# A change to a kernel

A Trainium2 kernel in Tile. Each change is traced through the code before it is run; then its result is given, and at the end why.

## The inputs

The reference program's inputs, by name, type and shape:

~~~text
x: float32 [4, 512, 256]
ctx_768: float32 [4, 512, 192]
L0_attn_conv_w: float32 [256, 1, 4]
L0_attn_conv_b: float32 [256]
L0_attn_qk_w: float32 [512, 256]
L0_attn_v_w: float32 [512, 256]
L0_attn_g_w: float32 [512, 256]
L0_attn_g_b: float32 [512]
L0_attn_o_w: float32 [256, 512]
L0_attn_ln_g: float32 [256]
L0_attn_ln_b: float32 [256]
L0_attn_freqs: float32 [16, 32]
L0_attn_gamma: float32 [16, 1, 1]
L0_xattn_Wq: float32 [256, 256]
L0_xattn_bq: float32 [256]
L0_xattn_Wk: float32 [192, 256]
L0_xattn_bk: float32 [256]
L0_xattn_Wv: float32 [192, 256]
L0_xattn_bv: float32 [256]
L0_xattn_Wo: float32 [256, 256]
L0_xattn_bo: float32 [256]
L0_ffn_gate_w: float32 [12, 256]
L0_ffn_expert_bias: float32 [12]
L0_ffn_w1: float32 [8, 512, 256]
L0_ffn_w2: float32 [8, 256, 512]
L1_attn_W_f: float32 [768, 256]
L1_attn_b_f: float32 [768]
L1_attn_W_down: float32 [256, 384]
L1_xattn_W_d2v: float32 [256, 192]
L1_xattn_b_d2v: float32 [256]
L1_xattn_W_img: float32 [256, 256]
L1_xattn_b_img: float32 [256]
L1_xattn_W_txt: float32 [256, 256]
L1_xattn_b_txt: float32 [256]
L1_xattn_W_att0: float32 [128, 256]
L1_xattn_b_att0: float32 [128]
L1_xattn_W_att1: float32 [128, 256]
L1_xattn_b_att1: float32 [128]
L1_xattn_W_f1: float32 [1024, 512]
L1_xattn_b_f1: float32 [1024]
L1_xattn_W_f2: float32 [256, 1024]
L1_xattn_b_f2: float32 [256]
L1_ffn_w_gate: float32 [8, 256]
L1_ffn_w_in: float32 [8, 1024, 256]
L1_ffn_w_out: float32 [8, 256, 1024]
~~~

## The kernel

This version passes the check below. Parts that the changes do not touch are left out, as marked.

~~~python
import math
from contextlib import ExitStack
import concourse.bass as bass
import concourse.tile as tile
from concourse import bass_isa, mybir
from concourse._compat import with_exitstack
from concourse.masks import make_identity
F32 = mybir.dt.float32
F32R = mybir.dt.float32r
BF16 = mybir.dt.bfloat16
I32 = mybir.dt.int32
AF = mybir.ActivationFunctionType
ALU = mybir.AluOpType
AX = mybir.AxisListType
PSUM = bass.MemoryType.PSUM
P = 128
NB = 4
T = 512
D = 256
N = NB * T
QT = T // P
NT = N // P
DC = D // P
EPS = 1e-5
PI_A = 6.28125
PI_B = 0.0019340515136718750
PI_C = 1.25566566566703841e-06
TWO_PI_INV = 0.15915494309189535
MAGIC = 12582912.0
FLT_MAX = 3.4028234663852886e38
CLAMP = 10000.0
class Kernel:
    def __init__(self, ctx, tc, a, out):
        self.ctx, self.tc, self.nc, self.a, self.out = ctx, tc, tc.nc, a, out
        nc = self.nc
        self.const = ctx.enter_context(tc.tile_pool(name="const", bufs=1))
        self.keep = ctx.enter_context(tc.tile_pool(name="keep", bufs=1))
        self.h_pool = ctx.enter_context(tc.tile_pool(name="h", bufs=2))
        self.small = ctx.enter_context(tc.tile_pool(name="small", bufs=4))
        self.open_psum()
        ctx.callback(self.close_psum)
        self.risks = self.keep.tile([P, 4 * NB], F32, name="risks")
        self.fine = self.keep.tile([P, NB], F32, name="fine")
        self.x = self.keep.tile([P, NT, D], F32, name="x_sb")
        for b in range(NB):
            nc.sync.dma_start(
                self.x[:, self.tiles(b), :],
                a["x"][b * T : (b + 1) * T, :].rearrange("(i p) d -> p i d", p=P),
            )
        self.ht = self.keep.tile([P, DC, N], F32, name="ht")
        self.ident = self.const.tile([P, P], F32, name="ident")
        make_identity(nc, self.ident)
        self.ones = self.const.tile([P, P], F32, name="ones_pp")
        nc.gpsimd.memset(self.ones, 1.0)
        self.magic = self.const.tile([P, 1], F32, name="magic")
        nc.gpsimd.memset(self.magic, MAGIC)
        self.by_head = self.const.tile([P, 4, 16], F32, name="by_head")
        self.spread = self.const.tile([16, 4, P], F32, name="spread")
# ... lines 59 to 75 left out
        self.sum_row = self.const.tile([P, 4, 16], F32, name="sum_row")
# ... lines 77 to 86 left out
        self.iota12 = self.const.tile([P, 12], F32, name="iota12")
        nc.gpsimd.iota(
            self.iota12, pattern=[[1, 12]], base=0, channel_multiplier=0, allow_small_or_imprecise_dtypes=True
        )
        self.iota12_up = self.const.tile([P, 12], F32, name="iota12_up")
        nc.vector.tensor_scalar_add(self.iota12_up, self.iota12, 64.0)
    def open_psum(self):
        self.psum = ExitStack()
        self.ps1 = self.psum.enter_context(self.tc.tile_pool(name="ps1", bufs=4, space=PSUM))
        self.ps2 = self.psum.enter_context(self.tc.tile_pool(name="ps2", bufs=2, space=PSUM))
    def close_psum(self):
        self.psum.close()
    @staticmethod
    def tiles(b):
        return slice(b * QT, (b + 1) * QT)
    @staticmethod
    def cols(b):
        return slice(b * T, (b + 1) * T)
    def load(self, pool, name, shape=None, src=None, eng=None):
        src = self.a[name] if src is None else src
        t = pool.tile(list(shape or src.shape), F32, name=f"{name}_sb")
        (eng or self.nc.sync).dma_start(t, src)
        return t
    def load_rows(self, pool, name, p=P):
        src = self.a[name]
        n, f = src.shape
        t = pool.tile([p, n // p, f], F32, name=f"{name}_sb")
        self.nc.sync.dma_start(t, src.rearrange("(c p) f -> p c f", p=p))
        return t
    def load_all(self, pool, name):
        src = self.a[name]
        t = pool.tile([P, src.shape[1]], F32, name=f"{name}_sb")
        self.nc.sync.dma_start(t, src.to_broadcast([P, src.shape[1]]))
        return t
    def bank(self, name):
        return self.ps1.tile([P, 512], F32, tag="bank", name=name)
    def pair(self, name):
        return self.ps2.tile([P, 2, 512], F32, tag="pair", name=name)
    def rstd(self, var, n):
        nc = self.nc
        v = self.small.tile([P, n], F32, tag="ln_v", name="ln_v")
        nc.vector.tensor_scalar_add(v, var, EPS)
        s = self.small.tile([P, n], F32, tag="ln_s", name="ln_s")
        nc.scalar.activation(s, v, AF.Sqrt)
        y = self.small.tile([P, n], F32, tag="ln_y", name="ln_y")
        nc.vector.reciprocal(y, s)
        u = self.small.tile([P, n], F32, tag="ln_u", name="ln_u")
# ... lines 134 to 136 left out
        r = self.small.tile([P, n], F32, tag="ln_r", name="ln_r")
        nc.vector.tensor_mul(r, y, u)
        return r
    def normed(self, dst, srcs):
        nc, n = self.nc, len(srcs)
        st = self.small.tile([P, n, nc.vector.BN_STATS_DIM], F32, tag="ln_st", name="ln_st")
        mv = self.small.tile([P, n, nc.vector.BN_AGGR_DIM], F32, tag="ln_mv", name="ln_mv")
        for i, s in enumerate(srcs):
            nc.vector.bn_stats(st[:, i, :], s)
            nc.vector.bn_aggr(mv[:, i, :], st[:, i, :])
        r = self.rstd(mv[:, :, 1], n)
        for i, s in enumerate(srcs):
            nc.vector.tensor_scalar(dst[:, i, :], s, mv[:, i, 0:1], r[:, i : i + 1], ALU.subtract, ALU.mult)
    def layer_norm(self, b):
        h = self.h_pool.tile([P, QT, D], F32, tag="h", name=f"h_{b}")
        self.normed(h, [self.x[:, t, :] for t in range(NT)[self.tiles(b)]])
        return h
    def turned(self, h, dst):
        nc = self.nc
        for c in range(DC):
            ps = self.bank("turn")
            for i in range(QT):
                nc.tensor.transpose(ps[:, i * P : (i + 1) * P], h[:, i, c * P : (c + 1) * P], self.ident)
            if c % 2:
                nc.scalar.copy(dst(c), ps)
            else:
                nc.vector.tensor_copy(dst(c), ps)
    def product(self, out, pairs):
        for i, (lhs_t, rhs) in enumerate(pairs):
            self.nc.tensor.matmul(out, lhs_t, rhs, start=(i == 0), stop=(i == len(pairs) - 1))
def l0_attn(k):
    nc, tc, a = k.nc, k.tc, k.a
    with tc.tile_pool(name="l0a_w", bufs=1) as wp, tc.tile_pool(name="l0a", bufs=2) as wk:
# ... lines 170 to 175 left out
        one_row = wp.tile([P, T], F32, name="one_row")
        nc.gpsimd.memset(one_row, 1.0)
        time = wp.tile([P, T], F32, name="time")
        nc.gpsimd.iota(time, pattern=[[1, T]], base=0, channel_multiplier=0, allow_small_or_imprecise_dtypes=True)
        cos = wp.tile([P, 4, T], F32, name="cos")
        for m in range(4):
            ang = wk.tile([P, T], F32, tag="t0", name=f"ang_{m}")
            nc.vector.tensor_scalar_mul(ang, time, freqs[:, m : m + 1])
            turns = wk.tile([P, T], F32, tag="t1", name=f"turns_{m}")
# ... lines 185 to 191 left out
        dec = wp.tile([16, 2, T], F32, name="dec")
        power = wp.tile([16, 10], F32, name="power")
# ... lines 194 to 201 left out
        decay = wp.tile([P, 4, 2, T], F32, name="decay")
# ... lines 203 to 207 left out
        for b in range(NB):
            h = k.layer_norm(b)
            hp = wk.tile([P, DC, T + 3], F32, tag="hp", name=f"hp_{b}")
            nc.gpsimd.memset(hp[:, :, 0:3], 0.0)
            k.turned(h, lambda c: hp[:, c, 3:])
            xc = wk.tile([P, DC, T], F32, tag="xc", name=f"xc_{b}")
# ... lines 214 to 221 left out
            q = wk.tile([P, 4, T + 1], F32, tag="q", name=f"q_{b}")
            nc.gpsimd.memset(q[:, :, 0:1], 0.0)
            vgd = wk.tile([P, 4, T], F32, tag="vgd", name=f"vgd_{b}")
            sq = wk.tile([P, 4, T], F32, tag="sq", name=f"sq_{b}", bufs=1)
            for m in range(4):
# ... lines 227 to 234 left out
                g = wk.tile([P, T], F32, tag="t0", name=f"g_{b}_{m}")
# ... lines 236 to 240 left out
            rn = wk.tile([16, T], F32, tag="rn", name=f"rn_{b}")
# ... lines 242 to 244 left out
            o = wk.tile([P, 4, T], F32, tag="o", name=f"o_{b}")
            for m in range(4):
# ... lines 247 to 249 left out
                term = wk.tile([P, T], F32, tag="t1", name=f"term_{b}_{m}")
                nc.gpsimd.tensor_add(term, q[:, m, 0:T], cos[:, m, :])
                nc.vector.tensor_mul(term, term, vgd[:, m, :])
                mem = wk.tile([P, T], F32, tag="t2", name=f"mem_{b}_{m}")
                nc.vector.tensor_tensor_scan(mem, one_row, term, 0.0, ALU.mult, ALU.add)
                qr = wk.tile([P, T], F32, tag="t3", name=f"qr_{b}_{m}")
# ... lines 256 to 261 left out
            y = wk.tile([P, QT, D], F32, tag="y", name=f"y_{b}")
# ... lines 263 to 268 left out
def l0_xattn_clamped(k):
    nc, tc = k.nc, k.tc
    with (
        tc.tile_pool(name="l0x_w", bufs=1) as wp,
        tc.tile_pool(name="l0x", bufs=2) as wk,
        tc.tile_pool(name="l0x_s", bufs=6) as sp,
    ):
        w_q, w_o = k.load_rows(wp, "Wq"), k.load_rows(wp, "Wo")
        w_k, w_v = k.load_rows(wp, "Wk", 96), k.load_rows(wp, "Wv", 96)
        b_q, b_k = k.load(wp, "bq"), k.load(wp, "bk")
        b_v, b_o = k.load_all(wp, "bv"), k.load_all(wp, "bo")
        quarters = [slice(32 * r, 32 * r + 32) for r in range(4)]
        mean_w = wp.tile([P, 1], F32, name="mean_w")
        nc.gpsimd.memset(mean_w, 1.0 / T)
        att = wp.tile([P, 4, N], F32, name="att")
        mean_v = wp.tile([P, NB * 4], F32, name="mean_v")
        nans = wp.tile([P, 2 * NB * 4], F32, name="nans")
        for b in range(NB):
# ... lines 287 to 291 left out
            ctx = wk.tile([96, 2, T], F32, tag="ctx", name=f"ctx_{b}")
            nc.sync.dma_start(ctx, k.a["ctxT"][:, k.cols(b)].rearrange("(c p) t -> p c t", p=96))
            qt = wk.tile([P, 4, T], F32, tag="qt", name=f"qt_{b}")
            kt = wk.tile([P, 4, T], F32, tag="kt", name=f"kt_{b}")
            for m in range(4):
# ... lines 297 to 303 left out
                for j, t in enumerate((qt, kt)):
                    is_nan = wk.tile([P, T], F32, tag="is_nan", name=f"is_nan_{b}_{m}_{j}")
# ... lines 306 to 308 left out
            v = wk.tile([P, QT, 16, 32], F32, tag="v", name=f"v_{b}")
# ... lines 310 to 326 left out
            for m in range(4):
                av = k.bank(f"av_{b}_{m}")
                for i in range(QT):
                    tag, cut = f"{b}_{m}_{i}", slice(i * P, (i + 1) * P)
                    top = sp.tile([P, 4], F32, tag="top", name=f"top_{tag}")
                    e = wk.tile([P, 4, T], F32, tag="e", name=f"e_{tag}")
# ... lines 333 to 343 left out
                    et = wk.tile([P, 4, QT, P], F32, tag="et", name=f"et_{tag}")
# ... lines 345 to 360 left out
            rs = wk.tile([16, T], F32, tag="rs", name=f"rs_{b}")
# ... lines 362 to 366 left out
        bad = k.small.tile([P, 1], F32, tag="bad", name="bad")
        nc.vector.tensor_reduce(bad, nans, AX.X, ALU.max)
        bad_all = k.small.tile([P, 1], F32, tag="bad", name="bad_all")
        nc.gpsimd.partition_all_reduce(bad_all, bad, P, bass_isa.ReduceOp.max)
        mask = k.small.tile([P, 1], I32, tag="mask", name="mask")
        nc.vector.tensor_copy(mask, bad_all)
        for b in range(NB):
            for m in range(4):
# ... lines 375 to 378 left out
                )
            for i2 in range(0, QT, 2):
                ps = k.bank(f"xo_{b}_{i2}").rearrange("p (i d) -> p i d", d=D)
                for i in range(2):
                    at = b * T + (i2 + i) * P
                    k.product(ps[:, i, :], [(att[:, m, at : at + P], w_o[:, m, :]) for m in range(4)])
                t = b * QT + i2
                nc.vector.tensor_add(k.x[:, t : t + 2, :], k.x[:, t : t + 2, :], ps)
def l0_xattn(k):
    nc, tc = k.nc, k.tc
    k.close_psum()
    with ExitStack() as es:
        pool = lambda n, bufs, **kw: es.enter_context(tc.tile_pool(name=n, bufs=bufs, **kw))
        wp, wk, sp = pool("l0x_w", 1), pool("l0x", 2), pool("l0x_s", 3)
        ps_misc, ps_s = pool("l0x_misc", 2, space=PSUM), pool("l0x_score", 3, space=PSUM)
        dram = pool("l0x_d", 3, space=bass.MemoryType.DRAM)
        def bank(name):
            return ps_misc.tile([P, 512], F32, tag="bank", name=name)
        w_o, w_v = k.load_rows(wp, "Wo"), k.load_rows(wp, "Wv", 96)
        b_o = k.load_all(wp, "bo")
        w, bias = {}, {}
        for n, p, scale in (("k", 96, 1.0), ("q", P, 0.25)):
            w[n] = wp.tile([p, 2, 256], F32, name=f"w_{n}")
            wide = wk.tile([P, 2, T], F32, tag="e", name=f"wide_{n}", bufs=12)[:p]
            nc.sync.dma_start(wide, k.a[f"W{n}"].rearrange("(c p) f -> p c f", p=p))
            nc.gpsimd.tensor_scalar_mul(
                w[n].rearrange("p c (h d) -> p c h d", d=16),
                wide.rearrange("p c (h d) -> p c h d", d=32)[:, :, :, :16],
                scale,
            )
            bias[n] = wp.tile([P, 2], F32, name=f"b_{n}")
            src = k.a[f"b{n}"].rearrange("(r d) m -> r d m", d=32)
            for m in range(4):
                at = 64 * (m % 2)
                nc.gpsimd.dma_start(bias[n][at : at + 64, m // 2 : m // 2 + 1], src[:, :16, m])
            nc.gpsimd.tensor_scalar_mul(bias[n], bias[n], scale)
        v_bias = wp.tile([P, 4], F32, name="v_bias")
        nc.gpsimd.memset(v_bias, 0.0)
# ... lines 417 to 419 left out
        v_wide = wk.tile([P, 4, P], F32, tag="v_wide", name="v_wide", bufs=1)
        nc.vector.tensor_copy(v_wide, v_bias[:, :, None].to_broadcast([P, 4, P]))
        ps = bank("v_bias")
        k.product(ps[:, :D], [(v_wide[:, m, :], w_o[:, m, :]) for m in range(4)])
        nc.vector.tensor_add(b_o, b_o, ps[:, :D])
        weighed = [wp.tile([P, QT, 4, 32], F32, name=f"weighed_{j}") for j in range(2)]
        for t in weighed:
            nc.gpsimd.memset(t, 0.0)
        atts, ctxs, vs, fars, sides, es_of, tops_of_unit = {}, {}, {}, {}, {}, {}, {}
        def tokens(b):
            h = k.layer_norm(b)
            for c in range(DC):
                ps = bank("turn")
                for i in range(QT):
                    nc.tensor.transpose(ps[:, i * P : (i + 1) * P], h[:, i, c * P : (c + 1) * P], k.ident)
                nc.scalar.copy(k.ht[:, c, k.cols(b)], ps)
            xb = k.x[:, k.tiles(b), :]
            nc.gpsimd.tensor_add(xb, xb, b_o[:, None, :].to_broadcast([P, QT, D]))
        def values(b):
            ctx = ctxs[b] = wk.tile([96, 2, T], F32, tag="ctx", name=f"ctx_{b}")
            nc.sync.dma_start(ctx, k.a["ctxT"][:, k.cols(b)].rearrange("(c p) t -> p c t", p=96))
            v = vs[b] = wk.tile([P, QT, 16, 16], F32, tag="v", name=f"v_{b}")
            for j2 in range(0, QT, 2):
                ps = bank(f"v_{b}_{j2}").rearrange("p (i d) -> p i d", d=D)
                for j in range(2):
                    at = (j2 + j) * P
                    k.product(ps[:, j, :], [(ctx[:, c, at : at + P], w_v[:, c, :]) for c in range(2)])
                nc.scalar.copy(v[:, j2 : j2 + 2].rearrange("p i h d -> p i (h d)"), ps)
        def split(b, mc, n):
            cut = slice(mc * P, (mc + 1) * P)
            moving = ctxs[b] if n == "k" else k.ht[:, :, k.cols(b)]
            ps = bank(f"{n}_{b}_{mc}")
            k.product(ps, [(w[n][:, c, cut], moving[:, c, :]) for c in range(2)])
            two = wk.tile([P, 2, T], F32R, tag=f"two_{n}", name=f"two_{n}_{b}_{mc}")
            one = bias[n][:, mc : mc + 1]
            nc.scalar.activation(two[:, 0, :], ps, AF.Identity, bias=one)
            nc.vector.scalar_tensor_tensor(
                two[:, 1, :], ps, one, two[:, 0, :].bitcast(F32), ALU.add, ALU.subtract
            )
            far = dram.tile([2, 16, 8, T], F32, tag=f"far_{n}", name=f"far_{n}_{b}_{mc}")
            for j in range(2):
                nc.sync.dma_start(far[j].rearrange("d h t -> h d t"), two[:, j, :].bitcast(F32))
            fars[n, b, mc] = far
        def gather(b, mc):
            far_k, far_q = fars["k", b, mc], fars["q", b, mc]
            key = wk.tile([P, 4, T], F32R, tag="key", name=f"key_{b}_{mc}")
            query = wk.tile([P, 4, T], F32R, tag="query", name=f"query_{b}_{mc}")
            for h in range(2):
                for r in range(2):
                    at = 64 * h + 32 * r
                    nc.sync.dma_start(
                        key[at : at + 32].bitcast(F32), far_k[:, :, h::2, :].rearrange("s d h t -> (s d) h t")
                    )
                    nc.sync.dma_start(
                        query[at : at + 32].bitcast(F32),
                        far_q[r : r + 1, :, h::2, :].to_broadcast([2, 16, 4, T]),
                    )
            sides[b, mc] = key, query
        def exponents(u, p, j):
            b, m = divmod(u, 4)
            key, query = sides[b, m // 2]
            pair = 2 * (m % 2) + p
            if (p, j) == (0, 0):
                tops_of_unit[u] = sp.tile([P, QT, 4], F32, tag="tops", name=f"tops_{u}")
            ps = ps_s.tile([P, 2, T], F32, tag="score", name=f"score_{u}_{p}_{j}")
            for i in range(2):
                rows = slice(64 * i, 64 * i + 64)
                nc.tensor.matmul(
                    ps[:, i, :], key[rows, pair, j * P : (j + 1) * P], query[rows, pair, :], start=True, stop=True
                )
            top = tops_of_unit[u][:, j, 2 * p : 2 * p + 2]
            nc.vector.tensor_reduce(top, ps, AX.X, ALU.max, negate=True)
            e = es_of[u, p, j] = wk.tile([P, 2, T], F32, tag="e", name=f"e_{u}_{p}_{j}", bufs=12)
            for i in range(2):
                nc.scalar.activation(e[:, i, :], ps[:, i, :], AF.Exp, bias=top[:, i : i + 1])
        def weigh(u):
            b, m = divmod(u, 4)
            tops = tops_of_unit[u]
            greatest(k, k.risks[:, u : u + 1], tops.rearrange("p j h -> p (j h)"))
            low = sp.tile([P, 4], F32, tag="low", name=f"low_{u}")
            nc.vector.tensor_reduce(low, tops.rearrange("p j h -> p h j"), AX.X, ALU.min)
            ps = bank(f"low_{u}")
            nc.tensor.transpose(ps[:4, :P], low, k.ident)
            least = sp.tile([4, 1], F32, tag="least", name=f"least_{u}")
            nc.vector.tensor_reduce(least, ps[:4, :P], AX.X, ALU.min)
            diag = sp.tile([4, 4], F32, tag="diag", name=f"diag_{u}")
            nc.vector.tensor_scalar_mul(diag, k.ident[:4, :4], least)
            k.product(ps[:, P : P + 4], [(k.ones[:4, :], diag)])
            behind = sp.tile([P, QT, 4], F32, tag="behind", name=f"behind_{u}")
            nc.vector.tensor_sub(behind, ps[:, None, P : P + 4].to_broadcast([P, QT, 4]), tops)
            wt = weighed[u % 2]
            nc.scalar.activation(wt[:, :, :, 16], behind, AF.Exp)
            nc.gpsimd.tensor_mul(
                wt[:, :, :, 0:16],
                vs[b][:, :, 4 * m : 4 * m + 4, :],
                wt[:, :, :, 16:17].to_broadcast([P, QT, 4, 16]),
            )
        avs = {}
        def gather_values(u, js):
            b, m = divmod(u, 4)
            if js[0] == 0:
                avs[u] = bank(f"av_{u}")
            for j in js:
                for h in range(4):
                    nc.tensor.matmul(
                        avs[u][32 * h : 32 * h + 32, :],
                        weighed[u % 2][:, j, h, :],
                        es_of[u, h // 2, j][:, h % 2, :],
                        start=(j == 0),
                        stop=(j == QT - 1),
                    )
            if js[-1] == QT - 1:
                nc.scalar.copy(atts[b][:, m, :], avs[u])
        def share(b):
            att = atts[b]
            far = dram.tile([4, 4, T], F32, tag="far_sum", name=f"far_sum_{b}")
            nc.sync.dma_start(far, att[16:P:32])
            inverse = sp.tile([P, 64], F32, tag="inverse", name=f"inverse_{b}")
            flat = "a b (c t) -> (a b c) t"
            nc.sync.dma_start(inverse, far.rearrange(flat, t=64))
            fine = sp.tile([P, 64], F32, tag="fine", name=f"fine_{b}")
            nc.vector.tensor_scalar(fine, inverse, 1e-20, None, ALU.is_gt)
            nc.vector.tensor_reduce(k.fine[:, b : b + 1], fine, AX.X, ALU.min)
            nc.vector.tensor_scalar_max(inverse, inverse, 1e-30)
            nc.vector.reciprocal(inverse, inverse)
            back = dram.tile([4, 4, T], F32, tag="far_inverse", name=f"far_inverse_{b}")
            nc.sync.dma_start(back.rearrange(flat, t=64), inverse)
            shares = wk.tile([P, 4, T], F32, tag="shares", name=f"shares_{b}", bufs=1)
            for r in range(4):
                nc.sync.dma_start(
                    shares[32 * r : 32 * r + 32], back[r : r + 1].to_broadcast([32, 4, T])
                )
            nc.gpsimd.tensor_mul(att, att, shares)
        def project(b, i2):
            att = atts[b]
            ps = bank(f"xo_{b}_{i2}").rearrange("p (i d) -> p i d", d=D)
            for i in range(2):
                at = (i2 + i) * P
                k.product(ps[:, i, :], [(att[:, m, at : at + P], w_o[:, m, :]) for m in range(4)])
            t = b * QT + i2
            nc.vector.tensor_add(k.x[:, t : t + 2, :], k.x[:, t : t + 2, :], ps)
        values(0)
        split(0, 0, "k")
        tokens(0)
        split(0, 0, "q")
        gather(0, 0)
        split(0, 1, "k")
        split(0, 1, "q")
        gather(0, 1)
        units = 4 * NB
        for u in range(units + 1):
            b, m = divmod(u, 4)
            if m == 0 and b < NB:
                atts[b] = wk.tile([P, 4, T], F32, tag="att", name=f"att_{b}")
            then = {n: [] for n in range(8)}
            if u:
                then[1].append(lambda: weigh(u - 1))
                then[3].append(lambda: gather_values(u - 1, (0, 1)))
                then[5].append(lambda: gather_values(u - 1, (2, 3)))
                if m == 0:
                    then[5].append(lambda: share(b - 1))
            if 1 <= b < NB and m == 2:
                then[0].append(lambda: project(b - 1, 0))
                then[2].append(lambda: project(b - 1, 2))
            if b + 1 < NB:
                if m == 0:
                    then[2].append(lambda: values(b + 1))
                    then[6].append(lambda: tokens(b + 1))
                elif m == 1:
                    then[2].append(lambda: split(b + 1, 0, "k"))
                    then[4].append(lambda: split(b + 1, 0, "q"))
                elif m == 2:
                    then[0].append(lambda: gather(b + 1, 0))
                    then[4].append(lambda: split(b + 1, 1, "k"))
                    then[6].append(lambda: split(b + 1, 1, "q"))
            if m == 0 and 1 <= b < NB:
                then[0].append(lambda: gather(b, 1))
            for n in range(8):
                if u < units:
                    exponents(u, n // 4, n % 4)
                for step in then[n]:
                    step()
        for i2 in (0, 2):
            project(NB - 1, i2)
    k.open_psum()
def top_two(k, lg, n):
    nc, small = k.nc, k.small
    wide = [P, QT, n]
    def spread(t):
        return t[:, :, None].to_broadcast(wide)
    iota = k.iota12[:, None, :n].to_broadcast(wide)
    iota_up = k.iota12_up[:, None, :n].to_broadcast(wide)
    left = lg
    tops, picks = [], []
    for which in range(2):
        top = small.tile([P, QT], F32, tag=f"top{which}", name=f"top{which}")
        nc.vector.tensor_reduce(top, left, AX.X, ALU.max)
        at = small.tile(wide, F32, tag="tt_at", name="tt_at")
        nc.vector.tensor_tensor(at, left, spread(top), ALU.is_equal)
        nc.vector.scalar_tensor_tensor(at, at, -64.0, iota_up, ALU.mult, ALU.add)
        first = small.tile([P, QT], F32, tag="tt_first", name="tt_first")
        nc.vector.tensor_reduce(first, at, AX.X, ALU.min)
        pick = small.tile(wide, F32, tag=f"pick{which}", name=f"pick{which}")
        nc.vector.tensor_tensor(pick, iota, spread(first), ALU.is_equal)
        if which == 0:
            cap = small.tile(wide, F32, tag="tt_cap", name="tt_cap")
            nc.vector.tensor_scalar(cap, pick, -2.0, 1.0, ALU.mult, ALU.add)
            left = small.tile(wide, F32, tag="tt_left", name="tt_left")
            nc.vector.scalar_tensor_tensor(left, cap, FLT_MAX, lg, ALU.mult, ALU.min)
        tops.append(top)
        picks.append(pick)
    gap = small.tile([P, QT], F32, tag="tt_gap", name="tt_gap")
    nc.vector.tensor_sub(gap, tops[0], tops[1])
    share = small.tile([P, 2, QT], F32, tag="tt_share", name="tt_share")
    for which, sign in enumerate((1.0, -1.0)):
        nc.scalar.activation(share[:, which, :], gap, AF.Sigmoid, scale=sign)
        nc.vector.tensor_mul(picks[which], picks[which], spread(share[:, which, :]))
    w = small.tile(wide, F32, tag="tt_w", name="tt_w", bufs=NB)
    nc.vector.tensor_add(w, picks[0], picks[1])
    return w
def gate(k, b, ht, w_gate, bias, n):
    nc = k.nc
    ps = k.bank(f"gate_{b}")[:, : QT * n].rearrange("p (i e) -> p i e", e=n)
    for i in range(QT):
        at = b * T + i * P
        k.product(ps[:, i, :], [(ht[:, c, at : at + P], w_gate[:, c, :]) for c in range(DC)])
    lg = k.small.tile([P, QT, n], F32, tag="lg", name=f"lg_{b}")
    if bias is None:
        nc.vector.tensor_copy(lg, ps)
    else:
        nc.vector.tensor_add(lg, ps, bias[:, None, :].to_broadcast([P, QT, n]))
    return top_two(k, lg, n)
def l0_ffn(k):
    nc, tc = k.nc, k.tc
    with tc.tile_pool(name="l0f_w", bufs=1) as wp, tc.tile_pool(name="l0f", bufs=2) as wk:
        w_gate, b_gate = k.load_rows(wp, "gate_wT"), k.load_all(wp, "gate_b")
        gates = []
        for b in range(NB):
# ... lines 658 to 661 left out
            zero = k.small.tile([P, QT], F32, tag="zero", name=f"zero_{b}")
# ... lines 663 to 666 left out
        for e in range(8):
            w1 = wk.tile([P, DC, 512], F32, tag="w1", name=f"w1_{e}")
            nc.sync.dma_start(w1, k.a["w1T"][e].rearrange("(c p) f -> p c f", p=P))
            w2 = wk.tile([P, 4, D], F32, tag="w2", name=f"w2_{e}")
            nc.sync.dma_start(w2, k.a["w2T"][e].rearrange("(c p) f -> p c f", p=P))
            for b in range(NB):
                act = wk.tile([P, 4, T], F32, tag="act", name=f"act_{e}_{b}")
# ... lines 674 to 682 left out
def l1_attn(k):
    nc, tc = k.nc, k.tc
    with tc.tile_pool(name="l1a_w", bufs=1) as wp, tc.tile_pool(name="l1a", bufs=2) as wk:
        w_f, w_down = k.load_rows(wp, "W_fT"), k.load_rows(wp, "W_downT")
        b_f = k.load(wp, "b_f")
        neg_b = wp.tile([P, 6], F32, name="neg_b")
        nc.vector.tensor_scalar_mul(neg_b, b_f, -1.0)
        for b in range(NB):
            h = k.layer_norm(b)
            k.turned(h, lambda c: k.ht[:, c, k.cols(b)])
            state = wk.tile([P, 3, T], F32, tag="state", name=f"state_{b}")
            for m in range(3):
# ... lines 695 to 698 left out
                z = wk.tile([P, T], F32, tag="z", name=f"z_{b}_{m}")
                nc.scalar.activation(z, ps[:, 0, :], AF.Sigmoid, bias=b_f[:, m : m + 1])
                fade = wk.tile([P, T], F32, tag="fade", name=f"fade_{b}_{m}")
                nc.scalar.activation(fade, ps[:, 0, :], AF.Sigmoid, bias=neg_b[:, m : m + 1], scale=-1.0)
                g = wk.tile([P, T], F32, tag="g", name=f"g1_{b}_{m}")
                nc.scalar.activation(g, ps[:, 1, :], AF.Sigmoid, bias=b_f[:, 3 + m : 4 + m])
                up = wk.tile([P, T], F32, tag="up", name=f"up_{b}_{m}")
# ... lines 706 to 714 left out
class Ternary:
    def __init__(self, k, pool, tmp, name, p=P):
# ... lines 717 to 719 left out
        w = tmp.tile([p, c, fo], F32, tag="w", name=f"{name}_sb")
        nc.sync.dma_start(w, k.a[name].rearrange("(c p) f -> p c f", p=p))
        total = k.small.tile([p, 1], F32, tag="w_sum", name=f"{name}_sum")
        nc.vector.tensor_reduce(total, w, AX.XY, ALU.add, apply_absolute_value=True)
        ps = k.bank(f"{name}_total")
        k.product(ps[:, 0:1], [(k.ones[:p, :], total)])
        self.scale = pool.tile([P, 1], F32, name=f"{name}_scale")
        nc.vector.tensor_scalar(self.scale, ps[:, 0:1], 1.0 / (fi * fo), 1e-5, ALU.mult, ALU.max)
        half = k.small.tile([P, 2], F32, tag="w_half", name=f"{name}_half")
        nc.vector.tensor_scalar_mul(half[:, 0:1], self.scale, 0.5)
        nc.vector.tensor_scalar_mul(half[:, 1:2], self.scale, -0.5)
        low = tmp.tile([p, c, fo], BF16, tag="low", name=f"{name}_low")
        nc.vector.tensor_scalar(low, w, half[:p, 1:2], None, ALU.is_lt)
        self.q = pool.tile([p, c, fo], BF16, name=f"{name}_q")
        flat = "p c f -> p (c f)"
# ... lines 735 to 737 left out
class Steps:
    def __init__(self, k, tops, pool, name):
        nc = k.nc
        self.k = k
        one = k.small.tile([P, 1], F32, tag="st_one", name=f"{name}_one")
        nc.vector.tensor_reduce(one, tops, AX.X, ALU.max)
        top = k.small.tile([P, 1], F32, tag="st_top", name=f"{name}_top")
        nc.gpsimd.partition_all_reduce(top, one, P, bass_isa.ReduceOp.max)
        self.step = pool.tile([P, 1], F32, name=f"{name}_step")
        nc.vector.tensor_scalar(self.step, top, 1e-8, 1.0 / 127.0, ALU.max, ALU.mult)
        self.inverse = pool.tile([P, 1], F32, name=f"{name}_inverse")
        nc.vector.reciprocal(self.inverse, self.step)
    def quantize(self, dst, src, tmp, on_act=False):
        nc, p = self.k.nc, src.shape[0]
        t = tmp.tile(list(src.shape), F32, tag="q_tmp", name="q_tmp")
        if on_act:
            nc.scalar.activation(t, src, AF.Identity, scale=self.inverse[:p], bias=self.k.magic[:p])
        else:
            nc.vector.tensor_scalar(t, src, self.inverse[:p], MAGIC, ALU.mult, ALU.add)
        nc.vector.tensor_scalar_sub(dst, t, MAGIC)
    def scale_with(self, weight, pool, name):
        s = pool.tile([P, 1], F32, name=name)
        self.k.nc.vector.tensor_mul(s, weight.scale, self.step)
        return s
def greatest(k, dst, src):
    k.nc.vector.tensor_reduce(dst, src, AX.X, ALU.max, apply_absolute_value=True)
def l1_images(k):
    nc, tc = k.nc, k.tc
    late = k.late = k.ctx.enter_context(tc.tile_pool(name="late", bufs=1))
    with tc.tile_pool(name="l1i_w", bufs=2) as tw:
# ... lines 768 to 773 left out
    k.img_mean = late.tile([P, DC, NB], F32, name="img_mean")
    k.q_cat = late.tile([P, DC, N], BF16, name="q_cat")
    k.folded = late.tile([P, DC, 8, D], F32, name="folded")
    k.keys = ExitStack()
    kp = k.keys.enter_context(tc.tile_pool(name="keys", bufs=1))
    k.key_t = [kp.tile([P, N], F32, name=f"key_t{n}") for n in range(2)]
    k.key = [kp.tile([P, NT, P], F32, name=f"key{n}") for n in range(2)]
    with tc.tile_pool(name="l1i", bufs=1) as wp, tc.tile_pool(name="l1i_t", bufs=2) as wk:
# ... lines 782 to 784 left out
        tops = wp.tile([P, 2 * NB], F32, name="ctx_tops")
        nc.vector.memset(tops, 0.0)
        ctx = wk.tile([96, 2, N], F32, tag="wide", name="ctx_all")
# ... lines 788 to 793 left out
        steps = Steps(k, tops, wp, "ctx")
        q_ctx = wk.tile([96, 2, N], BF16, tag="q", name="q_ctx")
# ... lines 796 to 799 left out
        q_vis = wk.tile([P, DC, N], BF16, tag="q", name="q_vis")
# ... lines 801 to 807 left out
        q_img = wk.tile([P, DC, N], BF16, tag="q", name="q_img")
# ... lines 809 to 828 left out
def linear_t(k, pool, name, weight, q, scale, bias):
    out = pool.tile([P, DC, N], F32, tag="wide", name=f"{name}_t")
    chunks = weight.q.shape[1]
    for b in range(NB):
        for m in range(DC):
            ps = k.bank(f"{name}_{b}_{m}")
            k.product(
                ps, [(weight.q[:, c, m * P : (m + 1) * P], q[:, c, k.cols(b)]) for c in range(chunks)]
            )
            k.nc.vector.tensor_scalar(out[:, m, k.cols(b)], ps, scale, bias[:, m : m + 1], ALU.mult, ALU.add)
    return out
def tops_of(k, pool, name, t, extra=0):
    tops = pool.tile([P, DC * NB + extra], F32, name=name)
    for b in range(NB):
        for c in range(DC):
            at = DC * b + c
            greatest(k, tops[:, at : at + 1], t[:, c, k.cols(b)])
    return tops
def l1_xattn(k):
    nc, tc, late = k.nc, k.tc, k.late
    with (
        tc.tile_pool(name="l1x_a", bufs=1) as wp,
        tc.tile_pool(name="l1x_t", bufs=2) as wk,
        tc.tile_pool(name="l1x_s", bufs=6) as sp,
    ):
# ... lines 854 to 861 left out
        q_txt = wp.tile([P, DC, N], BF16, name="q_txt")
# ... lines 863 to 865 left out
        for n in range(2):
            for b in range(NB):
                halves = wk.tile([P, T], F32, tag="halves", name=f"halves_{n}_{b}")
                nc.gpsimd.tensor_add(halves, fused[:, 0, k.cols(b)], fused[:, 1, k.cols(b)])
                et = wk.tile([P, QT, T], F32, tag="et", name=f"bet_{n}_{b}")
                for i2 in range(0, QT, 2):
                    sc = k.pair(f"bsc_{n}_{b}_{i2}")
                    top = sp.tile([P, 2], F32, tag="btop", name=f"btop_{n}_{b}_{i2}")
# ... lines 874 to 878 left out
                    for i in range(2):
                        e = wk.tile([P, T], F32, tag="be", name=f"be_{n}_{b}_{i2 + i}", bufs=4)
                        total = sp.tile([P, 1], F32, tag="btotal", name=f"btotal_{n}_{b}_{i2 + i}")
# ... lines 882 to 898 left out
        tops = tops_of(k, wp, "cat_tops", fused, extra=1)
        greatest(k, tops[:, DC * NB :], k.img_mean.rearrange("p c b -> p (c b)"))
        steps = Steps(k, tops, wp, "cat")
        q_mean = wp.tile([P, DC, NB], BF16, name="q_mean")
# ... lines 903 to 906 left out
        mean_part = late.tile([P, 8, NB], F32, name="mean_part")
        ps = k.bank("mean_part")[:, : 8 * NB].rearrange("p (f b) -> p f b", b=NB)
# ... lines 909 to 916 left out
    with tc.tile_pool(name="l1x_h", bufs=1) as wh, tc.tile_pool(name="l1x_u", bufs=2) as wk:
        hid = wh.tile([P, 8, N], F32, name="hid")
        tops = wh.tile([P, 8 * NB], F32, name="hid_tops")
# ... lines 920 to 930 left out
        for b in range(NB):
            q_hid = wk.tile([P, 8, T], BF16, tag="q_hid", name=f"q_hid_{b}")
# ... lines 933 to 936 left out
            for i in range(QT):
                at = slice(i * P, (i + 1) * P)
                k.product(ps[:, i, :], [(q_hid[:, f, at], k.w_f2.q[:, f, :]) for f in range(8)])
            xb = k.x[:, k.tiles(b), :]
            nc.vector.scalar_tensor_tensor(xb, ps, f2_scale, xb, ALU.mult, ALU.add)
def l1_fold(k):
    nc, tc = k.nc, k.tc
    with tc.tile_pool(name="l1f_w", bufs=2) as wk:
        for e in range(8):
            w_in = wk.tile([P, 8, D], F32, tag="w_in", name=f"w_in_{e}")
            nc.sync.dma_start(w_in, k.a["w_in"][e].rearrange("(c p) d -> p c d", p=P))
            w_out = wk.tile([P, 8, D], F32, tag="w_out", name=f"w_out_{e}")
            nc.sync.dma_start(w_out, k.a["w_outT"][e].rearrange("(c p) d -> p c d", p=P))
            ps = k.bank(f"fold_{e}").rearrange("p (c d) -> p c d", d=D)
            for c in range(DC):
                k.product(ps[:, c, :], [(w_in[:, j, c * P : (c + 1) * P], w_out[:, j, :]) for j in range(8)])
            nc.scalar.copy(k.folded[:, :, e, :], ps)
def l1_ffn(k):
    nc, tc = k.nc, k.tc
    with tc.tile_pool(name="l1f", bufs=1) as wp:
        w_gate = k.load_rows(wp, "w_gateT")
        for b in range(NB):
            h = k.layer_norm(b)
            k.turned(h, lambda c: k.ht[:, c, k.cols(b)])
            w = gate(k, b, k.ht, w_gate, None, 8)
            for i in range(QT):
                at = b * T + i * P
                xt = k.x[:, b * QT + i, :]
                for e4 in range(0, 8, 4):
                    ps = k.pair(f"y_{b}_{i}_{e4}").rearrange("p a (e d) -> p (a e) d", d=D)
                    for e2 in range(0, 4, 2):
                        k.product(
                            ps[:, e2 : e2 + 2, :],
                            [
                                (k.ht[:, c, at : at + P], k.folded[:, c, e4 + e2 : e4 + e2 + 2, :])
                                for c in range(DC)
                            ],
                        )
                    for e in range(4):
                        nc.vector.scalar_tensor_tensor(
                            xt, ps[:, e, :], w[:, i, e4 + e : e4 + e + 1], xt, ALU.mult, ALU.add
                        )
            nc.sync.dma_start(
                k.out[b * T : (b + 1) * T, :].rearrange("(i p) d -> p i d", p=P), k.x[:, k.tiles(b), :]
            )
SAFE = CLAMP - 200.0
def settle(k, flag):
    nc = k.nc
    bad = k.small.tile([P, 3], F32, tag="bad", name="bad")
    nc.vector.tensor_reduce(bad[:, 0:1], k.risks, AX.X, ALU.max)
    nc.vector.tensor_scalar(bad[:, 0:1], bad[:, 0:1], SAFE, None, ALU.is_gt)
    nc.vector.tensor_reduce(bad[:, 1:2], k.fine, AX.X, ALU.min)
    nc.vector.tensor_scalar(bad[:, 1:2], bad[:, 1:2], 0.5, None, ALU.is_lt)
    nc.vector.tensor_max(bad[:, 2:3], bad[:, 0:1], bad[:, 1:2])
    all_bad = k.small.tile([P, 1], F32, tag="all_bad", name="all_bad")
    nc.gpsimd.partition_all_reduce(all_bad, bad[:, 2:3], P, bass_isa.ReduceOp.max)
    nc.vector.tensor_copy(flag, all_bad[0:1, :])
FAST = [l0_attn, l0_xattn, l1_images, l1_fold, l0_ffn, l1_attn, l1_xattn, l1_ffn]
GENERAL = [l0_attn, l0_xattn_clamped, l1_images, l1_fold, l0_ffn, l1_attn, l1_xattn, l1_ffn]
@with_exitstack
def decoder(ctx: ExitStack, tc: tile.TileContext, a, out):
    nc = tc.nc
    flags = ctx.enter_context(tc.tile_pool(name="flags", bufs=1))
    flag = flags.tile([1, 1], I32, name="flag")
    with ExitStack() as own:
        k = Kernel(own, tc, a, out)
        for layer in FAST:
            layer(k)
            if layer is l0_xattn:
                settle(k, flag)
    again = nc.values_load(flag[0:1, 0:1], min_val=0, max_val=1)
    with tc.If(again > 0), ExitStack() as own:
        k = Kernel(own, tc, a, out)
        for layer in GENERAL:
            layer(k)
def _arrays(v):
    import numpy as np
    def by_part(w, n=P):
        return w.reshape(-1, n).T
    def by_heads(w):
        wide = np.zeros((w.shape[0], 16, 32), w.dtype)
        wide[:, :, :16] = w.reshape(-1, 16, 16)
        return wide.reshape(-1, 512)
    def row(w):
        return w.reshape(1, -1)
    got = {
# ... lines 1023 to 1033 left out
        "gamma": v["L0_attn_gamma"].reshape(16, 1),
        "ctxT": v["ctx_768"].reshape(N, 192).T,
        "Wq": by_heads(v["L0_xattn_Wq"]),
        "bq": by_part(by_heads(row(v["L0_xattn_bq"]))),
# ... lines 1038 to 1071 left out
def _program(arrays):
    import concourse.bacc as bacc
    nc = bacc.Bacc("TRN2", target_bir_lowering=False, num_devices=1)
    a = {
        n: nc.dram_tensor(f"in_{n}", w.shape, mybir.dt.from_np(w.dtype), kind="ExternalInput").ap()
        for n, w in arrays.items()
    }
    out = nc.dram_tensor("out", (N, D), F32, kind="ExternalOutput").ap()
    with tile.TileContext(nc) as tc:
        decoder(tc, a, out)
    return nc
def kernel(**inputs):
    import numpy as np
    from concourse.bass_utils import run_bass_kernel_spmd
    arrays = _arrays({n: np.asarray(w) for n, w in inputs.items()})
    nc = _program(arrays)
    r = run_bass_kernel_spmd(nc, [{f"in_{n}": w for n, w in arrays.items()}], core_ids=[0])
    return r.results[0]["out"].reshape(NB, T, D)
~~~

## The check

Each version is built for the chip and then run in the instruction-level simulator with its race detector on. The run must end, and the outputs must be finite and agree with the reference within bounds. A version can fail by a data race, a semaphore race, a deadlock, NaN or inf, wrong values, a read of memory that it has not written, or a refusal by the build. The simulator fills memory that was never written with NaN and refuses most reads of bytes that still belong to an earlier tile. Tile gives a tile its slot at its first write; tiles of one tag take their slots in the order in which the code first writes them, while other ready work may be reordered; a deadlock over slots is found when the kernel is built.

## Change 1, to the kernel above

~~~diff
--- before.py
+++ after.py
@@ -39,7 +39,7 @@
         self.small = ctx.enter_context(tc.tile_pool(name="small", bufs=4))
         self.open_psum()
         ctx.callback(self.close_psum)
-        self.risks = self.keep.tile([P, 4 * NB], F32, name="risks")
+        self.tops = self.keep.tile([P, 4 * NB, QT, 4], F32, name="tops")
         self.fine = self.keep.tile([P, NB], F32, name="fine")
         self.x = self.keep.tile([P, NT, D], F32, name="x_sb")
         for b in range(NB):
@@ -425,31 +425,41 @@
         weighed = [wp.tile([P, QT, 4, 32], F32, name=f"weighed_{j}") for j in range(2)]
         for t in weighed:
             nc.gpsimd.memset(t, 0.0)
-        atts, ctxs, vs, fars, sides, es_of, tops_of_unit = {}, {}, {}, {}, {}, {}, {}
+        atts, ctxs, vs, fars, sides, es_of, normal, avs = {}, {}, {}, {}, {}, {}, {}, {}
+        def pinned(out, pairs):
+            for i, (lhs_t, rhs) in enumerate(pairs):
+                tc.keep_in_program_order(
+                    nc.tensor.matmul(out, lhs_t, rhs, start=(i == 0), stop=(i == len(pairs) - 1))
+                )
         def tokens(b):
-            h = k.layer_norm(b)
-            for c in range(DC):
-                ps = bank("turn")
-                for i in range(QT):
-                    nc.tensor.transpose(ps[:, i * P : (i + 1) * P], h[:, i, c * P : (c + 1) * P], k.ident)
-                nc.scalar.copy(k.ht[:, c, k.cols(b)], ps)
+            normal[b] = k.layer_norm(b)
             xb = k.x[:, k.tiles(b), :]
-            nc.gpsimd.tensor_add(xb, xb, b_o[:, None, :].to_broadcast([P, QT, D]))
-        def values(b):
-            ctx = ctxs[b] = wk.tile([96, 2, T], F32, tag="ctx", name=f"ctx_{b}")
-            nc.sync.dma_start(ctx, k.a["ctxT"][:, k.cols(b)].rearrange("(c p) t -> p c t", p=96))
-            v = vs[b] = wk.tile([P, QT, 16, 16], F32, tag="v", name=f"v_{b}")
-            for j2 in range(0, QT, 2):
-                ps = bank(f"v_{b}_{j2}").rearrange("p (i d) -> p i d", d=D)
-                for j in range(2):
-                    at = (j2 + j) * P
-                    k.product(ps[:, j, :], [(ctx[:, c, at : at + P], w_v[:, c, :]) for c in range(2)])
-                nc.scalar.copy(v[:, j2 : j2 + 2].rearrange("p i h d -> p i (h d)"), ps)
+            for i in range(QT):
+                nc.gpsimd.tensor_add(xb[:, i, :], xb[:, i, :], b_o)
+        def turn(b, c):
+            ps = bank(f"turn_{b}_{c}")
+            for i in range(QT):
+                tc.keep_in_program_order(
+                    nc.tensor.transpose(
+                        ps[:, i * P : (i + 1) * P], normal[b][:, i, c * P : (c + 1) * P], k.ident
+                    )
+                )
+            nc.scalar.copy(k.ht[:, c, k.cols(b)], ps)
+        def values(b, j2):
+            if j2 == 0:
+                ctxs[b] = wk.tile([96, 2, T], F32, tag="ctx", name=f"ctx_{b}")
+                nc.sync.dma_start(ctxs[b], k.a["ctxT"][:, k.cols(b)].rearrange("(c p) t -> p c t", p=96))
+                vs[b] = wk.tile([P, QT, 16, 16], F32, tag="v", name=f"v_{b}")
+            ps = bank(f"v_{b}_{j2}").rearrange("p (i d) -> p i d", d=D)
+            for j in range(2):
+                at = (j2 + j) * P
+                pinned(ps[:, j, :], [(ctxs[b][:, c, at : at + P], w_v[:, c, :]) for c in range(2)])
+            nc.scalar.copy(vs[b][:, j2 : j2 + 2].rearrange("p i h d -> p i (h d)"), ps)
         def split(b, mc, n):
             cut = slice(mc * P, (mc + 1) * P)
             moving = ctxs[b] if n == "k" else k.ht[:, :, k.cols(b)]
             ps = bank(f"{n}_{b}_{mc}")
-            k.product(ps, [(w[n][:, c, cut], moving[:, c, :]) for c in range(2)])
+            pinned(ps, [(w[n][:, c, cut], moving[:, c, :]) for c in range(2)])
             two = wk.tile([P, 2, T], F32R, tag=f"two_{n}", name=f"two_{n}_{b}_{mc}")
             one = bias[n][:, mc : mc + 1]
             nc.scalar.activation(two[:, 0, :], ps, AF.Identity, bias=one)
@@ -479,34 +489,26 @@
             b, m = divmod(u, 4)
             key, query = sides[b, m // 2]
             pair = 2 * (m % 2) + p
-            if (p, j) == (0, 0):
-                tops_of_unit[u] = sp.tile([P, QT, 4], F32, tag="tops", name=f"tops_{u}")
             ps = ps_s.tile([P, 2, T], F32, tag="score", name=f"score_{u}_{p}_{j}")
             for i in range(2):
                 rows = slice(64 * i, 64 * i + 64)
-                nc.tensor.matmul(
-                    ps[:, i, :], key[rows, pair, j * P : (j + 1) * P], query[rows, pair, :], start=True, stop=True
-                )
-            top = tops_of_unit[u][:, j, 2 * p : 2 * p + 2]
+                pinned(ps[:, i, :], [(key[rows, pair, j * P : (j + 1) * P], query[rows, pair, :])])
+            top = k.tops[:, u, j, 2 * p : 2 * p + 2]
             nc.vector.tensor_reduce(top, ps, AX.X, ALU.max, negate=True)
             e = es_of[u, p, j] = wk.tile([P, 2, T], F32, tag="e", name=f"e_{u}_{p}_{j}", bufs=12)
             for i in range(2):
                 nc.scalar.activation(e[:, i, :], ps[:, i, :], AF.Exp, bias=top[:, i : i + 1])
         def weigh(u):
             b, m = divmod(u, 4)
-            tops = tops_of_unit[u]
-            greatest(k, k.risks[:, u : u + 1], tops.rearrange("p j h -> p (j h)"))
-            low = sp.tile([P, 4], F32, tag="low", name=f"low_{u}")
-            nc.vector.tensor_reduce(low, tops.rearrange("p j h -> p h j"), AX.X, ALU.min)
-            ps = bank(f"low_{u}")
-            nc.tensor.transpose(ps[:4, :P], low, k.ident)
-            least = sp.tile([4, 1], F32, tag="least", name=f"least_{u}")
-            nc.vector.tensor_reduce(least, ps[:4, :P], AX.X, ALU.min)
-            diag = sp.tile([4, 4], F32, tag="diag", name=f"diag_{u}")
-            nc.vector.tensor_scalar_mul(diag, k.ident[:4, :4], least)
-            k.product(ps[:, P : P + 4], [(k.ones[:4, :], diag)])
+            key_top = sp.tile([P, QT, 4], F32, tag="key_top", name=f"key_top_{u}")
+            nc.gpsimd.tensor_scalar_mul(key_top, k.tops[:, u], -1.0)
+            top = sp.tile([P, QT, 4], F32, tag="head_top", name=f"head_top_{u}")
+            flat = "p j h -> p (j h)"
+            nc.gpsimd.partition_all_reduce(top.rearrange(flat), key_top.rearrange(flat), P, bass_isa.ReduceOp.max)
+            nc.gpsimd.tensor_tensor(top[:, 0:2], top[:, 0:2], top[:, 2:4], ALU.max)
+            nc.gpsimd.tensor_tensor(top[:, 0:1], top[:, 0:1], top[:, 1:2], ALU.max)
             behind = sp.tile([P, QT, 4], F32, tag="behind", name=f"behind_{u}")
-            nc.vector.tensor_sub(behind, ps[:, None, P : P + 4].to_broadcast([P, QT, 4]), tops)
+            nc.gpsimd.tensor_sub(behind, key_top, top[:, 0:1, :].to_broadcast([P, QT, 4]))
             wt = weighed[u % 2]
             nc.scalar.activation(wt[:, :, :, 16], behind, AF.Exp)
             nc.gpsimd.tensor_mul(
@@ -514,13 +516,12 @@
                 vs[b][:, :, 4 * m : 4 * m + 4, :],
                 wt[:, :, :, 16:17].to_broadcast([P, QT, 4, 16]),
             )
-        avs = {}
-        def gather_values(u, js):
+        def gather_values(u, j):
             b, m = divmod(u, 4)
-            if js[0] == 0:
+            if j == 0:
                 avs[u] = bank(f"av_{u}")
-            for j in js:
-                for h in range(4):
+            for h in range(4):
+                tc.keep_in_program_order(
                     nc.tensor.matmul(
                         avs[u][32 * h : 32 * h + 32, :],
                         weighed[u % 2][:, j, h, :],
@@ -528,7 +529,8 @@
                         start=(j == 0),
                         stop=(j == QT - 1),
                     )
-            if js[-1] == QT - 1:
+                )
+            if j == QT - 1:
                 nc.scalar.copy(atts[b][:, m, :], avs[u])
         def share(b):
             att = atts[b]
@@ -549,20 +551,22 @@
                 nc.sync.dma_start(
                     shares[32 * r : 32 * r + 32], back[r : r + 1].to_broadcast([32, 4, T])
                 )
-            nc.gpsimd.tensor_mul(att, att, shares)
-        def project(b, i2):
+            for m in range(4):
+                nc.gpsimd.tensor_mul(att[:, m, :], att[:, m, :], shares[:, m, :])
+        def project(b, i):
             att = atts[b]
-            ps = bank(f"xo_{b}_{i2}").rearrange("p (i d) -> p i d", d=D)
-            for i in range(2):
-                at = (i2 + i) * P
-                k.product(ps[:, i, :], [(att[:, m, at : at + P], w_o[:, m, :]) for m in range(4)])
-            t = b * QT + i2
-            nc.vector.tensor_add(k.x[:, t : t + 2, :], k.x[:, t : t + 2, :], ps)
-        values(0)
+            ps = bank(f"xo_{b}_{i}")[:, :D]
+            pinned(ps, [(att[:, m, i * P : (i + 1) * P], w_o[:, m, :]) for m in range(4)])
+            xt = k.x[:, b * QT + i, :]
+            nc.vector.tensor_add(xt, xt, ps)
+        values(0, 0)
         split(0, 0, "k")
         tokens(0)
+        for c in range(DC):
+            turn(0, c)
         split(0, 0, "q")
         gather(0, 0)
+        values(0, 2)
         split(0, 1, "k")
         split(0, 1, "q")
         gather(0, 1)
@@ -572,35 +576,42 @@
             if m == 0 and b < NB:
                 atts[b] = wk.tile([P, 4, T], F32, tag="att", name=f"att_{b}")
             then = {n: [] for n in range(8)}
+            def after(n, f, *args):
+                then[n].append((f, *args))
             if u:
-                then[1].append(lambda: weigh(u - 1))
-                then[3].append(lambda: gather_values(u - 1, (0, 1)))
-                then[5].append(lambda: gather_values(u - 1, (2, 3)))
+                after(0, weigh, u - 1)
+                for j in range(QT):
+                    after(4 + j, gather_values, u - 1, j)
                 if m == 0:
-                    then[5].append(lambda: share(b - 1))
+                    after(7, share, b - 1)
             if 1 <= b < NB and m == 2:
-                then[0].append(lambda: project(b - 1, 0))
-                then[2].append(lambda: project(b - 1, 2))
+                after(3, project, b - 1, 0)
+            if 1 <= b < NB and m == 3:
+                for i in range(1, 4):
+                    after(i, project, b - 1, i)
             if b + 1 < NB:
                 if m == 0:
-                    then[2].append(lambda: values(b + 1))
-                    then[6].append(lambda: tokens(b + 1))
+                    after(1, values, b + 1, 0)
+                    after(2, values, b + 1, 2)
+                    after(3, tokens, b + 1)
                 elif m == 1:
-                    then[2].append(lambda: split(b + 1, 0, "k"))
-                    then[4].append(lambda: split(b + 1, 0, "q"))
+                    after(1, split, b + 1, 0, "k")
+                    after(2, turn, b + 1, 0)
+                    after(2, turn, b + 1, 1)
+                    after(3, split, b + 1, 0, "q")
                 elif m == 2:
-                    then[0].append(lambda: gather(b + 1, 0))
-                    then[4].append(lambda: split(b + 1, 1, "k"))
-                    then[6].append(lambda: split(b + 1, 1, "q"))
+                    after(0, gather, b + 1, 0)
+                    after(1, split, b + 1, 1, "k")
+                    after(2, split, b + 1, 1, "q")
             if m == 0 and 1 <= b < NB:
-                then[0].append(lambda: gather(b, 1))
+                after(0, gather, b, 1)
             for n in range(8):
                 if u < units:
                     exponents(u, n // 4, n % 4)
-                for step in then[n]:
-                    step()
-        for i2 in (0, 2):
-            project(NB - 1, i2)
+                for f, *args in then[n]:
+                    f(*args)
+        for i in range(QT):
+            project(NB - 1, i)
     k.open_psum()
 def top_two(k, lg, n):
     nc, small = k.nc, k.small
@@ -983,7 +994,7 @@
 def settle(k, flag):
     nc = k.nc
     bad = k.small.tile([P, 3], F32, tag="bad", name="bad")
-    nc.vector.tensor_reduce(bad[:, 0:1], k.risks, AX.X, ALU.max)
+    greatest(k, bad[:, 0:1], k.tops.rearrange("p u j h -> p (u j h)"))
     nc.vector.tensor_scalar(bad[:, 0:1], bad[:, 0:1], SAFE, None, ALU.is_gt)
     nc.vector.tensor_reduce(bad[:, 1:2], k.fine, AX.X, ALU.min)
     nc.vector.tensor_scalar(bad[:, 1:2], bad[:, 1:2], 0.5, None, ALU.is_lt)
~~~

### Trace

1. The hunks, in order.
 - `risks` becomes `tops`, [P,16,4,4] F32, in `keep`.
 - `pinned` issues PE work through `tc.keep_in_program_order`.
 - `tokens` loses its transposes to `turn`, and the bias add is cut in four.
 - `values` takes one half per call; `split` uses `pinned`.
 - `exponents` writes `k.tops[:, u, j, ...]`.
 - `weigh` drops its PE transpose and product, with tags `low`, `least`, `diag`; the tag `tops` goes from `exponents`. It gains `key_top` and `head_top` on GpSimd.
 - `gather_values` takes one `j`; `share` multiplies in four pieces; `project` takes one row tile.
 - The prologue and the unit loop are reordered.
 - `settle` reduces `k.tops`.

2. Is every byte of `tops` written before it is read? `exponents(u, p, j)` writes `[:, u, j, 2*p : 2*p+2]`. For u=0, n=0..7 gives p=0,1 and j=0..3, all 16 values. u=7 and u=15 fill theirs the same way. `weigh(u-1)` runs at n=0 of unit u, after all eight writes of u-1. `settle` runs after all 16 units, so its `rearrange("p u j h -> p (u j h)")` meets 256 written values. The GENERAL path neither writes nor reads `tops`. Closed.

3. Does the new arithmetic in `weigh` equal the old? `tops` holds -max because of `negate=True`, so `key_top` = max. The old `low` and `least` gave -M per head h, and `behind` = -M - (-max) = max - M. Now the all-reduce gives the maximum over partitions for each (j,h). `top[:, 0:2]` against `[:, 2:4]`, then `0:1` against `1:2`, leaves M in j=0. `behind` = `key_top` - M, the same value and at most 0. The in-place operands coincide position by position. Every operand is in SBUF, so the GpSimd ban on PSUM is respected. The old guard took the absolute maximum per unit and then the maximum; `greatest` over everything gives the same number.

4. The all-reduce crosses partitions. The Trainium skill's GPSIMD engine reference warns that consecutive Pool instructions are not a barrier between Q7 cores. The tile accesses `key_top` -> `top` -> `behind` are visible to Tile, which generates the waits. The pairwise maxima stay on their own partitions. Closed by those tile dependencies.

5. Slots of `e`, 12. Units hold eight each. At u=1, n=0..3 brings e to 8+4=12. n=4 wants a 13th, yet `gather_values(0, 0)` is issued after `exponents(1, 1, 0)`. Is there a cycle? PE order is s4, g0, s5, g1, s6, g2, s7, g3.
 - s4 needs the `score` slot of s1, freed by e1, which has a slot.
 - g0 needs `weighed[0]`, the old `e` tiles and a bank. None depends on e4: `weigh` is issued at n=0.
 - g0 frees (0,0,0) and (0,1,0), so e4 and e5 get slots. g1 frees two for e6 and e7. s7 needs e4, which needs g0, earlier on PE.
 - g2 and g3 free four for n=0..3 of the next unit. A middle unit u=8 repeats this; on PE, u=16 issues only gathers.
 The two `wide_*` tiles free theirs before unit 0 needs them. This relies on g0 being free to pass the blocked activation on another engine; ready work may be reordered. If `keep_in_program_order` also tied PE behind earlier ACT work, g0 would be stuck. The printed lines apply it to PE instructions only, and that reading closes the chain.

6. Banks in `ps_misc`, two slots. `av` opens at n=4 and is copied at n=7; no other bank is opened at n=4..7. At n=1..3, m=1 opens k, turn, turn, q; m=2 opens k, q and project; m=3 opens three projects. Each is evacuated by ACT or DVE without waiting on a later PE instruction. `weigh` no longer needs one. PSUM space: score 3×2 + 2 = 8 banks, full as before.

7. Accumulation bits. `start=(j == 0)` for each h goes to partitions 32h, a separate quadrant. The skill's PSUM page says clearing covers the bank times the written quadrants, so the heads do not disturb each other. Interleaved score groups use other banks. In `values`, the j=0 group is complete before the j=1 group clears bits; only bits go, not data. `project` now has one group per bank. Sound.

8. Lifetimes in `l0x`. `vs[b+1]` at m=0, n=1 takes the slot of `vs[b-1]`, whose last reader `weigh(4b-1)` is at n=0 of the same unit. `ctxs[b+1]` replaces b-1, last read by its k splits. `gather(b+1, 0)` at m=2 takes the key slot of (b,0), last read at m=1, n=7; `gather(b, 1)` at m=0 takes that of (b-1,1), last read at m=3, n=7. `weighed[(u-1)%2]` was last read for u-3, in unit u-2. `att` of b is first written at unit 4b+1, n=7, after `project(b-2, 3)` at unit 4b-1.

9. Are sources ready in program order? For b=1: `values(1,0)` and `(1,2)` at u=0, n=1,2; `tokens(1)` n=3; u=1: split k n=1, both turns n=2, split q n=3; gather u=2, n=0; exponents need it at u=4. The second half is split at u=2, n=1,2, gathered at u=4, n=0 and needed at u=6. `share(0)` comes at u=4, n=7, after `gather_values(3, 3)` appended earlier; `project(0,0)` at u=6, n=3, projects 1..3 at u=7. After the loop `project(3, 0..3)` follows `share(3)`. All 16 row tiles are added once. `normal[b]` is a separate tile, so adding `b_o` to x does not alter it.

10. Space in the FAST `l0_xattn`, rounded to 32 bytes:
 - const 512+512+32+256+2048+256+64+64 = 3744; flags 32.
 - keep 1024+32+16384+16384 = 33824; h 8192.
 - small: visible tags 2016 × 4 = 8064 (no `mask` in FAST).
 - l0x_w 4096+2048+1024+4096+64+32+4096 = 15456.
 - l0x 49152+2048+8192×4+16384×3+8192 = 141312.
 - l0x_s (64×3+256×2)×3 = 2112.
 The sum is 212736 against about 212,800, leaving about 100. The old version is 960-96 = 864 lower. Deciding lines of `__init__` and `rstd` are partly left out, and the skill gives the limit only as about 208 KiB. The visible tiles fit, narrowly; unseen tiles could tip it.

11. Later layers carry 960 more bytes in `keep`. Their totals cannot be formed, since l1_images and l1_xattn are partly left out.

12. Weighing. Values, lifetimes, bank use and accumulation all close. The riskiest new access is e4 of each unit, whose slot is released by a gather issued after it; the PE order s4, g0 in step 5 closes it. The largest remaining doubt is space, refused at build if hidden tiles exceed about 100 bytes; next is a deadlock from a stricter ordering pin. Neither follows from printed lines, so the forecast is a pass.

Verdict before the run: it passes the check (chance of passing: 69 in 100).

### Result

The version was refused by the build.

~~~text
AssertionError: tensor_tensor on nc.gpsimd: max with in0 dt.float32, in1 dt.float32 and out dt.float32 has no Pool-engine datapath: with a floating-point out the Pool engine runs only pow, or add, subtract and mult on floating-point inputs (neuron-cc: NCC_IBIR766 "the Pool engine only supports pow/add/subtract/mult for float TensorTensor", or NCC_IXCG966 / NCC_IXCG083 when in0 is a 32- or 64-bit integer); use nc.vector.tensor_tensor
  line 1092, in _program: decoder(tc, a, out)
  line 1015, in decoder: layer(k)
  line 612, in l0_xattn: f(*args)
  line 508, in weigh: nc.gpsimd.tensor_tensor(top[:, 0:2], top[:, 0:2], top[:, 2:4], ALU.max)
~~~

## Trying a fix

The message refuses `tensor_tensor` on `nc.gpsimd`: a `max` whose inputs and output are all float32 has no Pool datapath. With a floating-point output a `tensor_tensor` on that engine runs only pow, or add, subtract and mult on floating-point inputs. Line 508, in `weigh`, is `nc.gpsimd.tensor_tensor(top[:, 0:2], top[:, 0:2], top[:, 2:4], ALU.max)`, new in the change, and `head_top` is F32. It is reached from line 612, where the unit loop calls `f(*args)`. The next line folds `0:1` with `1:2` by the same `ALU.max` and would be refused too. The multiply by -1.0 and `tensor_sub` use permitted operations. One repair is to fold on an engine with a float maximum. The message names `nc.vector.tensor_tensor`; `top` is in SBUF, so only the engine of both lines need change.

~~~diff
--- before.py
+++ after.py
@@ -506,6 +506,6 @@
             flat = "p j h -> p (j h)"
             nc.gpsimd.partition_all_reduce(top.rearrange(flat), key_top.rearrange(flat), P, bass_isa.ReduceOp.max)
-            nc.gpsimd.tensor_tensor(top[:, 0:2], top[:, 0:2], top[:, 2:4], ALU.max)
-            nc.gpsimd.tensor_tensor(top[:, 0:1], top[:, 0:1], top[:, 1:2], ALU.max)
+            nc.vector.tensor_tensor(top[:, 0:2], top[:, 0:2], top[:, 2:4], ALU.max)
+            nc.vector.tensor_tensor(top[:, 0:1], top[:, 0:1], top[:, 1:2], ALU.max)
             behind = sp.tile([P, QT, 4], F32, tag="behind", name=f"behind_{u}")
             nc.gpsimd.tensor_sub(behind, key_top, top[:, 0:1, :].to_broadcast([P, QT, 4]))
~~~

Both elementwise float maxima leave the Pool engine, and the other printed elementwise GpSimd arithmetic is add, subtract or multiply. Tile orders the all-reduce, the two maxima and `tensor_sub` through `top`. The maxima need only reductions of the finished unit, so they add no slot cycle before the first gather. Space is unchanged, with about 100 bytes spare by step 10. That margin, or a deadlock under the program-order pins, could still surface because the refusal came before scheduling; a pass is likelier. Chance of passing: 76 in 100.

The patched version passed the check.

The run confirms that the build accepts both maxima on Vector and that the whole version, with its pins and tiles, passes; the patched version was not run on a chip. The patch cures the fault. It gives up a small part of the change: `weigh` no longer runs its folds on GpSimd, so Vector does two more operations that wait for the all-reduce. The second fold was never refused by a run of its own.

## Why change 1 failed

The deciding rule comes from the build's message, and it goes by operator and dtype together: a float `tensor_tensor` on Pool is limited to a few arithmetic operators, wherever its operands lie.

Before the change, `weigh` took its minima with `nc.vector.tensor_reduce` and gave GpSimd only a `tensor_mul`, so no float comparison met the rule. `partition_all_reduce` with max is another instruction, and it builds.

On a chip. The build refuses this version, so no program exists and nothing reaches a chip.

The trace in hindsight. Step 3 went wrong. It named the two in-place maxima and tested only algebra, overlap and memory: "Every operand is in SBUF, so the GpSimd ban on PSUM is respected." That assumed an SBUF operand makes any ALU operator legal on `nc.gpsimd`. The operator, the engine and the F32 dtype are all printed. In the diff these are the only `nc.gpsimd.tensor_tensor` calls with `ALU.max`. In the printed kernel GpSimd's two-input work is add and mul, while an elementwise max such as `nc.vector.tensor_max` in `settle` sits on Vector. That contrast should have opened a question about the operator.

Step 6 leaves out m=0, where `values` opens a bank at n=1 and another at n=2; its conclusion survives. Step 12 ranked space and a stricter pin as the leading doubts. The patched version keeps each tile, the pinning and the gather order of the failing one, and it builds and runs, so neither doubt was a fault.

To carry over. When a change moves elementwise work onto GpSimd, check each instruction's ALU operator together with its dtypes, as well as its memory. By this message, a Pool `tensor_tensor` with a floating-point output allows only pow, or add, subtract and mult on floating-point inputs, so a float max is refused even though a max `partition_all_reduce` builds.
